# A change to a kernel

A Trainium2 kernel in raw Bass. Each change is traced through the code before it is run; then its result is given, and at the end why.

## The inputs

From the reference program:

~~~python
kernel_name = 'mk_xattn_ffn_d1_seqx_r4_b8bc81'
~~~

The reference program's inputs, by name, type and shape:

~~~text
x: float32 [8, 112, 1024]
ctx_4096: float32 [8, 375, 1024]
L0_xattn_Wq: float32 [1024, 4096]
L0_xattn_Wk: float32 [1024, 512]
L0_xattn_Wv: float32 [1024, 512]
L0_xattn_Wo: float32 [4096, 1024]
L0_ffn_gate_w: float32 [1024, 8]
L0_ffn_up_w: float32 [1024, 2048]
L0_ffn_down_w: float32 [2048, 1024]
L0_ffn_fc1_w: float32 [1024, 512]
L0_ffn_fc2_w: float32 [512, 1024]
L0_ffn_expert_w: float32 [512, 512]
L0_ffn_ln_gamma: float32 [1024]
L0_ffn_ln_beta: float32 [1024]
~~~

## The kernel

This version passes the check below. Parts that the changes do not touch are left out, as marked.

~~~python
from contextlib import ExitStack
import concourse.bass as bass
from concourse import mybir
F32 = mybir.dt.float32
F32R = mybir.dt.float32r
ALU = mybir.AluOpType
ACT = mybir.ActivationFunctionType
AX = mybir.AxisListType
P = 128
B, SQ, HID = 8, 112, 1024
SC = 375
NH, NKV, D = 32, 4, 128
G = NH // NKV
INT, LAT, NE = 2048, 512, 8
KEYS = SC + SQ
KP = 488
KT = KP // 4
# ... lines 18 to 30 stand in the diff
T_WO = T_Q + NH
T_FC1 = T_WO + NKV * NK
# ... lines 33 to 36 left out
EDGE = 4
SLAB_AT = (2 * list(range(EDGE)) + list(range(EDGE, NH - EDGE)) + 2 * list(range(NH - EDGE, NH))
           + list(range(T_WO, T_FC1)) + list(range(T_FC1 - NK, T_FC1))
           + 2 * list(range(T_FC1, T_EXP)) + list(range(T_EXP, N_SLABS)) + list(range(N_SLABS - NK, N_SLABS)))
P_Q2 = 2 * EDGE
# ... lines 42 to 55 left out
SEG1 = [g for r in range(4) for g in both("ln", r)] + weave(
    [("q", h * EDGE + m, m, h) for h in range(2) for m in range(EDGE)], {j: both("ln", 4 + j) for j in range(3)})
SEG_Q3 = [("q", P_Q3 + h * EDGE + m, NH - EDGE + m, h) for h in range(2) for m in range(EDGE)]
# ... lines 59 to 82 left out
C_SEG1 = 0
C_Q2 = C_SEG1 + len(SEG1)
C_Q3 = C_Q2 + 2 * (NH - 2 * EDGE)
C_KV = C_Q3 + len(SEG_Q3)
# ... lines 87 to 96 left out
H_SEG1 = hi_before(SEG1, 0)
H_Q2 = H_SEG1[-1]
H_Q3 = hi_before(SEG_Q3, H_Q2 + 2 * (NH - 2 * EDGE))
H_KV = H_Q3[-1]
H_SEG2 = hi_before(SEG2, H_KV + 8 * B)
H_FFN = H_SEG2[-1]
L_FFN = 2 * (LAT // P)
def xattn_ffn(nc, x, ctxT, slabs, wkv, gate, gamma, beta, out):
    with ExitStack() as top:
        def sb(name, cols, dt=F32):
            return top.enter_context(nc.sbuf_tensor(name, [P, cols], dt))
        def sem(name):
            return top.enter_context(nc.semaphore(name))
        def sems(name, n):
            return [sem(f"{name}{j}") for j in range(n)]
# ... lines 112 to 122 stand in the diff
        RC = sb("slab_split", 4 * SLAB, F32R)
        RD = sb("small_region", 2048, F32R)
        RAW = sb("slab_raw", 2 * SLAB)
        FB = sb("tile_region", 4096)
        YR = sb("y_region", NK * ROWS)
# ... lines 128 to 131 left out
        def part(t, at, n):
            return t[:, at:at + n]
        def f32(ap):
            return ap.bitcast(F32)
        def rows_hl(region, tiles):
            views, at_ = [], 0
            for first, end in PARTS:
                n = tiles * (end - first)
# ... lines 140 to 149 stand in the diff
        at = 0
        QB = [part(RB, at + s * 2 * QC, 2 * QC) for s in range(2)]
        at += 4 * QC
        KB = [part(RB, at + s * 2 * KP, 2 * KP) for s in range(2)]
        at += 4 * KP
        VB = [part(RB, at + s * 8 * D, 8 * D) for s in range(2)]
        assert at + 16 * D <= 8 * PIECE
# ... lines 157 to 165 stand in the diff
        CRAW = part(FB, 0, NK * SC).rearrange("p (k n) -> p k n", k=NK)
        PR = [part(FB, i * KP, KP) for i in range(QT)]
        XIN = [part(FB, s * HID, HID) for s in range(2)]
        XN = part(FB, 2 * HID, HID)
        BETA = part(FB, 3 * HID, HID)
        RWREP = part(FB, 0, ROWS).rearrange("p (r n) -> p r n", r=RT)
        RWB = part(FB, HID, ROWS)
        LGT = part(FB, 2 * HID, ROWS)
        RELU = part(FB, 3 * HID, 512)
        SQT = part(FB, 3 * HID + 512, 512)
        GAMMA = part(FB, 0, HID)
# ... lines 177 to 182 stand in the diff
        mv = small[:, 16:16 + 2 * RT].rearrange("p (r c) -> p r c", c=2)
        sd = small[:, 32:32 + RT]
# ... lines 185 to 197 left out
        LAST_USE.append([j for j in range(4) if order[j] is bank[5]][0])
# ... lines 199 to 201 left out
        def gb(c):
            return GB[c % 4]
        s_x = sems("x_loaded", RT)
        s_raw = sems("slab_loaded", 2)
        s_piece = sems("kv_piece_loaded", 2)
        s_ctx = sem("ctx_loaded")
# ... lines 208 to 214 stand in the diff
        s_x2st = sems("x2_stored", 2)
        s_misc = sem("gate_beta_loaded")
        s_gamma = sem("gamma_loaded")
        s_out = sems("out_stored", 2)
# ... lines 219 to 224 left out
        s_hi = sem("hi_of_group")
        s_ev = sem("group_taken")
        s_lo = sem("lo_of_tile")
        s_relu = sem("relu_done")
        s_whi = sem("slab_hi")
# ... lines 230 to 245 left out
        s_avl = sem("av_lo")
        s_zero = sem("y_zeroed")
# ... lines 248 to 252 left out
        s_o = sem("out_tile")
        top.enter_context(nc.allow_non_contiguous_dma(reason="scratch rows of 448 bytes"))
# ... lines 255 to 261 stand in the diff
            def load_slab(p, s, slab):
                sp.wait_ge(s_wlo, p - 1)
# ... lines 264 to 267 left out
            def next_slabs(p0, n):
                assert SLAB_AT[p0 + 2:p0 + n + 2] == list(range(SLAB_AT[p0 + 2], SLAB_AT[p0 + 2] + n))
                with sp.Fori(0, n // 2) as i:
                    for s in range(2):
                        load_slab(p0 + 2 + 2 * i + s, s, SLAB_AT[p0 + 2] + 2 * i + s)
            for r in range(RT):
                sp.dma_start(X7[:, r, :], x[r * P:(r + 1) * P, :]).then_inc(s_x[r], 16)
                if r in (3, 5):
                    s = (r - 3) // 2
# ... lines 277 to 300 stand in the diff
                    q_position(m + EDGE, g % 2, kv, g, C_Q2 + 2 * (m - EDGE))
            q_heads(0, EDGE, G - EDGE)
            with sp.Fori(1, NKV - 1) as kv:
                q_heads(kv, 0, G)
            sp.wait_ge(s_plo, NK)
            sp.dma_start(CRAW, ctxT[0]).then_inc(s_ctx, 16)
            q_heads(NKV - 1, 0, EDGE - 2)
# ... lines 308 to 315 stand in the diff
            next_slab(P_Q3)
            for p in range(P_Q3, P_WO):
                if p + 1 < P_WO:
                    next_slab(p + 1)
                if p == P_Q3 + EDGE:
# ... lines 321 to 334 stand in the diff
                    latents(b + 1, 1 - j)
                    sp.wait_ge(s_clo, b + 1)
# ... lines 337 to 351 stand in the diff
                        load_qk(0, u // 4, u // 4, u // 4)
                    if not more and u == 7:
                        for n in range(2):
                            load_v(n, n)
            with sp.Fori(0, B // 2 - 1) as i:
# ... lines 357 to 387 stand in the diff
            for s in range(2):
                sp.dma_start(XIN[s], x[s * P:(s + 1) * P, :]).then_inc(s_xin[s], 16)
            turns = slab_turns(SEG2)
            next_slab(P_SEG2)
            for j, g in enumerate(SEG2):
# ... lines 393 to 432 left out
        def _(pool):
            pool.memset(ident[:, :], 0.0).then_inc(s_const, 1)
            pool.memset(ones[:, :], 1.0).then_inc(s_const, 1)
# ... lines 436 to 442 stand in the diff
                pool.tensor_tensor(WS[s][1], RAWS[s], f32(WS[s][0]), ALU.subtract).then_inc(s_wlo, 1)
            def slabs_lo(p0, n):
                with pool.Fori(0, n // 2) as i:
                    for j in range(2):
                        slab_lo(p0 + 2 * i + j, 1 - j)
            def zero_pad(j):
                for l in range(2):
                    pool.memset(f32(HT[j][l][:, :, KEYS:KP]), 0.0).then_inc(s_pad, 1)
            def ctx_lo(b, j):
                pool.wait_ge(s_chi, b + 1)
                pool.tensor_tensor(HT[j][1][:, :, 0:SC], CRAW, f32(HT[j][0][:, :, 0:SC]),
                                   ALU.subtract).then_inc(s_clo, 1)
            slab_lo(0, 0)
            slabs_lo(1, P_Q3 + EDGE)
            slab_lo(P_Q3 + EDGE + 1, 1)
            pool.wait_ge(s_mm, C_Q3 + EDGE)
            pool.wait_ge(s_xt, XT_STORED)
            zero_pad(0)
            for p in range(P_Q3 + EDGE + 2, P_WO + 1):
                slab_lo(p, p % 2)
            pool.wait_ge(s_mm, C_KV)
            zero_pad(1)
            ctx_lo(1, 1)
# ... lines 466 to 473 stand in the diff
                for i in range(QT):
                    pool.wait_ge(s_rec, QT * n + i + 1)
                    pool.tensor_tensor(PR[i], PR[i], rrow[:, i:i + 1].broadcast_to([P, KP]),
# ... lines 477 to 484 stand in the diff
                slabs_lo(P_WO + 1 + kv * NK, NK)
            with pool.Fori(0, B - 1) as i:
                p_normalise((NKV - 1) * B + i + 1)
# ... lines 488 to 490 left out
            for j, g in enumerate(SEG2):
# ... lines 492 to 500 left out
        def _(act):
            def slab_hi(p, s, c):
                act.wait_ge(s_raw[s], 8 * p + 16 - 8 * s)
                act.wait_ge(s_mm, c)
                act.activation(WS[s][0], RAWS[s], ACT.Copy).then_inc(s_whi, 1)
            def next_hi(p0, n, c0):
                with act.Fori(0, n // 2) as i:
                    for s in range(2):
                        slab_hi(p0 + 1 + 2 * i + s, 1 - s, c0 + 4 * i + 2 * s)
            def hi(c, dst, src, scale=1.0):
                act.wait_ge(s_mm, c + 1)
                act.activation(dst, src, ACT.Copy, scale=scale).then_inc(s_hi, 1)
            def sqrt_var(r, n):
# ... lines 514 to 524 stand in the diff
            for r in range(2):
                sqrt_var(r, r)
            for j, g in enumerate(SEG1):
                c = C_SEG1 + j
                if g[0] == "ln":
# ... lines 530 to 532 left out
                    rows_hi(XT, r, h, c)
                    if (r, h) == (3, 1):
                        sqrt_var(4, 4)
                    if r == 1 and h == 1:
                        slab_hi(0, 0, c)
                else:
# ... lines 539 to 561 stand in the diff
            act.wait_ge(s_ev, C_Q2)
            with act.Fori(0, NK // 2 - 1) as i:
                for j in range(2):
# ... lines 565 to 572 stand in the diff
                act.activation(HT[j][0][:, :, 0:SC], CRAW, ACT.Copy).then_inc(s_chi, 1)
            for j, g in enumerate(SEG_Q3):
                _, p, m, h = g
                c = C_Q3 + j
                slab_hi(p + 1, (p + 1) % 2, c)
# ... lines 578 to 601 stand in the diff
                               accum_out=rowsum[:, i:i + 1]).then_inc(s_exp, 1)
            def attention(n, b, scores, av):
                for i in range(QT):
                    if av:
                        act.wait_ge(s_t, QT * (n - 1) + i + 1)
                        act.activation(PT[0][0:KT, :, i * P:(i + 1) * P],
                                       TB[RING[i]][0:KT, :].rearrange("p (t n) -> p t n", t=4),
                                       ACT.Copy).then_inc(s_pth, 1)
                    if scores and i >= 1:
                        exp(n, i - 1)
                if scores:
                    exp(n, QT - 1)
                if av:
                    for a in range(2):
# ... lines 616 to 622 stand in the diff
                    attention(kv * B + b + 1, b, True, True)
                next_hi(P_WO + kv * NK, NK, C_WO + kv * 2 * NK)
            with act.Fori(0, B - 1) as b:
                attention((NKV - 1) * B + b + 1, b, True, True)
            attention(NKV * B, B - 1, False, True)
# ... lines 628 to 634 left out
            for j, g in enumerate(SEG2):
# ... lines 636 to 643 left out
                if what == "exp":
                    n = PARTS[g[3]][1] - PARTS[g[3]][0]
                    act.wait_ge(s_ev, c + 1)
# ... lines 647 to 649 left out
            def up(p0, c0):
                with act.Fori(0, NK // 2) as i:
                    for s in range(2):
                        m = 2 * i + s
                        slab_hi(p0 + 1 + m, 1 - s, c0 + 2 * m)
                        for h, (first, end) in enumerate(PARTS):
                            c, n = c0 + 2 * m + h, end - first
                            act.wait_ge(s_mm, c + 1)
                            act.activation(RELU[:, 0:n], gb(C_FFN + 2 * s + h)[:, 0:n], ACT.Relu).then_inc(s_relu, 1)
                            act.wait_ge(s_ev, c + 1)
# ... lines 660 to 665 left out
            for j, g in enumerate(SEG3):
                if j in turns and turns[j] + 1 < N_POS:
                    slab_hi(turns[j] + 1, (turns[j] + 1) % 2, C_SEG3 + j + 1)
# ... lines 669 to 671 left out
        def _(dve):
# ... lines 673 to 676 left out
                dve.wait_ge(s_link, chain[0])
            def lo(c, h, dst, src, hi_of):
# ... lines 679 to 685 stand in the diff
                link(ins)
                dve.bn_aggr(mv[:, r, :], stats).then_inc(s_agg, 1)
# ... lines 688 to 691 left out
            def normalise(r, n, dst, src):
# ... lines 693 to 703 stand in the diff
            for r in range(2):
                x_stats(r)
            normalise(0, 0, X7[:, 0, :], X7[:, 0, :])
            for j, g in enumerate(SEG1):
                c = C_SEG1 + j
                if g[0] == "ln":
# ... lines 710 to 714 left out
                    rows_lo(XT, r, h, c, H_SEG1[j])
                    if (r, h) == (3, 1):
                        x_stats(4)
# ... lines 718 to 747 stand in the diff
            def max_of(n, i):
                dve.wait_ge(s_s, QT * n + i + 1)
                dve.reduce_max(negmax[:, i:i + 1], SB[RING[i]][:, 0:KEYS], AX.X, negate=True).then_inc(s_max, 1)
            def av_lo(n, b, a):
                dve.wait_ge(s_avh, 2 * n + a + 1)
                at_ = (slice(None), slice(4 * a, 4 * a + 4), bass.ds(b * SQ, SQ))
                dve.tensor_tensor(AT[1][at_], AV[a][:, 0:QH].rearrange("p (g n) -> p g n", g=4),
                                  f32(AT[0][at_]), ALU.subtract).then_inc(s_avl, 1)
            def attention(n, b, scores, av, pending=True):
                for i in range(QT):
                    if scores and i < QT - 1:
                        max_of(n, i)
                    if av and pending and i == QT - 1:
                        av_lo(n - 2, b - 1, 1)
                    if av:
                        dve.wait_ge(s_pth, QT * (n - 1) + i + 1)
                        cols = slice(i * P, (i + 1) * P)
                        dve.tensor_tensor(PT[1][0:KT, :, cols], TB[RING[i]][0:KT, :].rearrange("p (t n) -> p t n", t=4),
                                          f32(PT[0][0:KT, :, cols]), ALU.subtract).then_inc(s_ptl, 1)
                    if scores and i == 6:
                        reciprocal_sums(n, 0, 4)
                if scores:
                    max_of(n, QT - 1)
                    reciprocal_sums(n, 4, QT)
                if av:
                    av_lo(n - 1, b, 0)
            def add_to_y(c, c_static, m, h):
                dve.wait_ge(s_mm, c + 1)
                cols = slice(*PARTS[h])
                dve.tensor_tensor(Y[:, m, cols], Y[:, m, cols], gb(c_static)[:, 0:PARTS[h][1] - PARTS[h][0]],
                                  ALU.add).then_inc(s_ev, 1)
            def y_slabs(c0, c_static):
                with dve.Fori(0, NK // 2) as i:
# ... lines 781 to 788 stand in the diff
                    attention(kv * B + b + 1, b, True, True)
                av_lo(kv * B + B - 1, B - 1, 1)
                y_slabs(C_WO + kv * 2 * NK, C_WO)
            attention((NKV - 1) * B + 1, 0, True, True, False)
            with dve.Fori(1, B - 1) as b:
                attention((NKV - 1) * B + b + 1, b, True, True)
            attention(NKV * B, B - 1, False, True)
            av_lo(NKV * B - 1, B - 1, 1)
            dve.wait_ge(s_phi, 9)
            dve.tensor_tensor(GT[1][:, :, 0:NE], gate_raw[:, :].rearrange("p (k e) -> p k e", k=NK),
                              f32(GT[0][:, :, 0:NE]), ALU.subtract).then_inc(s_gs, 1)
            def x2_tile(c, r, h):
# ... lines 801 to 804 left out
                dve.tensor_tensor(XIN[r % 2][:, cols], XIN[r % 2][:, cols], gb(c)[:, :], ALU.add).then_inc(s_ev, 1)
                if h == 1:
                    dve.wait_ge(s_ev, c + 1)
                    mean_var(r, RT + r, [XIN[r % 2][:, 0:512], XIN[r % 2][:, 512:1024]])
                    normalise(r, RT + r, XN, XIN[r % 2])
            def routing_weights(c):
                dve.tensor_copy(lg, gb(c)[:, 0:RT * NE]).then_inc(s_ev, 1)
                dve.wait_ge(s_ev, c + 1)
# ... lines 813 to 819 left out
                for r in range(RT):
                    dve.tensor_scalar(RWREP[:, r, :], ones[:, :], rw[:, r:r + 1], None, ALU.mult).then_inc(s_rw, 1)
            n_lo = 0
            for j, g in enumerate(SEG2):
# ... lines 824 to 834 left out
                elif what == "logit":
                    dve.wait_ge(s_mm, c + 1)
                    dve.tensor_copy(LGT[0:NE, cols], gb(c)[0:NE, 0:n]).then_inc(s_ev, 1)
# ... lines 838 to 840 left out
                elif what == "routing":
                    cols = slice(*PARTS[g[1]])
                    dve.wait_ge(s_mm, c + 1)
                    dve.tensor_copy(RWB[:, cols], gb(c)[:, 0:cols.stop - cols.start]).then_inc(s_ev, 1)
                elif what == "exp":
                    dve.wait_ge(s_mm, c + 1)
                    dve.wait_ge(s_ev, c)
                    if n_lo:
                        dve.wait_ge(s_lo, n_lo)
                    dve.tensor_tensor(SQT[:, 0:n], gb(c)[:, 0:n], RWB[:, cols], ALU.mult).then_inc(s_ev, 1)
                    dve.wait_ge(s_hi, H_SEG2[j] + 1)
                    dve.tensor_tensor(IN[h][1][:, 4 + g[2], :], SQT[:, 0:n], f32(IN[h][0][:, 4 + g[2], :]),
                                      ALU.subtract).then_inc(s_lo, 1)
                    n_lo += 1
                elif what == "fc2":
                    dve.wait_ge(s_mm, c + 1)
                    dve.tensor_copy(Y[:, g[2], cols], gb(c)[:, 0:n]).then_inc(s_ev, 1)
            def up(f):
                with dve.Fori(0, NK // 2) as i:
                    for s in range(2):
                        for h, (first, end) in enumerate(PARTS):
# ... lines 862 to 864 left out
                            dve.scalar_tensor_tensor(out=SQT[:, 0:w], in0=gb(C_FFN + 2 * s + h)[:, 0:w], scalar=0.0,
                                                     in1=RELU[:, 0:w], op0=ALU.max, op1=ALU.mult).then_inc(s_ev, 1)
                            dve.wait_ge(s_hi, H_FFN + n + 1)
                            dve.tensor_tensor(IN[h][1][:, 2 * i + s, :], SQT[:, 0:w], f32(IN[h][0][:, 2 * i + s, :]),
                                              ALU.subtract).then_inc(s_lo, 1)
# ... lines 870 to 876 left out
            def z_out(c, r):
# ... lines 878 to 881 left out
                for h in range(2):
                    cols = slice(512 * h, 512 * h + 512)
                    dve.scalar_tensor_tensor(out=CEN[s][:, cols], in0=gb(c + h)[:, :], scalar=mv[:, r, 0:1],
                                             in1=GAMMA[:, cols], op0=ALU.subtract, op1=ALU.mult).then_inc(s_ev, 1)
                dve.wait_ge(s_ev, c + 2)
                dve.wait_ge(s_xin[s], 16 * ((RT + 1 - s) // 2 + r // 2 + 1))
                dve.scalar_tensor_tensor(out=CEN[s], in0=CEN[s], scalar=rs[:, r:r + 1], in1=XB[r],
                                         op0=ALU.mult, op1=ALU.add).then_inc(s_o, 1)
# ... lines 890 to 901 left out
        def _(pe):
            def bank_free(c):
                pe.wait_ge(s_ev, c - 3)
            def three(out_ap, w, a, first, last):
                pe.matmul(out_ap, w[0], a[0], start=first, stop=False)
                pe.matmul(out_ap, w[0], a[1], start=False, stop=False)
# ... lines 908 to 918 stand in the diff
                return AT[l][:, k, PARTS[h][0]:PARTS[h][1]]
# ... lines 920 to 931 left out
            for j, g in enumerate(SEG1):
                c = C_SEG1 + j
# ... lines 934 to 938 left out
                else:
                    _, p, m, h = g
# ... lines 941 to 955 stand in the diff
            with pe.Fori(0, B // 2) as i:
                for j in range(2):
# ... lines 958 to 961 left out
                    for u in range(8):
                        bank_free(C_KV + 8 * b + u)
                        dst = gb(C_KV + u)
# ... lines 965 to 978 left out
            def attention(n, s, loads, scores, with_av, ev):
                for i in range(QT):
                    if with_av:
                        pe.wait_ge(s_pn, QT * (n - 1) + i + 1)
                        if i < 3 and ev is not None:
                            pe.wait_ge(s_ev, ev - 3 + LAST_USE[i])
                        if i >= 3:
                            pe.wait_ge(s_ptl, QT * (n - 1) + FREED_BY[i])
                        for t in range(4):
                            last = pe.transpose(TB[RING[i]][0:KT, t * P:(t + 1) * P], PR[i][:, t * KT:(t + 1) * KT],
                                                ident[:, :])
                        last.then_inc(s_t, 1)
                    if scores:
                        if i == 0:
                            pe.wait_ge(s_qk[s], loads)
                        if i >= 3 or with_av:
                            pe.wait_ge(s_exp, QT * n + FREED_BY[i])
                        three(SB[RING[i]][:, 0:KP], [QB[s][:, l * QC + i * P:l * QC + (i + 1) * P] for l in range(2)],
                              [KB[s][:, l * KP:(l + 1) * KP] for l in range(2)], True, True).then_inc(s_s, 1)
                    if with_av:
                        if i == 3:
                            pe.wait_ge(s_v[1 - s], loads_of_v(n, s))
                            pe.wait_ge(s_avl, 1 + 2 * (n - 1))
                            if ev is not None:
                                pe.wait_ge(s_ev, ev - 3 + LAST_USE[3])
                        if i == 5:
                            pe.wait_ge(s_ptl, QT * (n - 1) + 4)
                            av(1 - s, 0, [0, 1])
                        if i == 6:
                            av(1 - s, 0, [2, 3]).then_inc(s_av, 1)
                        if i == 6:
                            pe.wait_ge(s_avl, 2 * n)
                            pe.wait_ge(s_ptl, QT * n)
                            av(1 - s, 1, range(4)).then_inc(s_av, 1)
# ... lines 1013 to 1020 stand in the diff
                        n = kv * B + 2 * i + j + 1
                        attention(n, 1 - j, loads_of_qk(n, 1 - j), True, True,
                                  C_WO + kv * 2 * NK if j == 0 else None)
                with pe.Fori(0, NK // 2) as i:
                    for s in range(2):
                        m = 2 * i + s
                        pe.wait_ge(s_wlo, P_WO + kv * NK + m + 1)
                        for h in range(2):
                            pe.wait_ge(s_avl, 2 + 2 * B * kv + (10, 2 * B)[h])
                            product(s, of_attention, h, 0, G, 0, C_WO + kv * 2 * NK + 2 * m + h, C_WO + 2 * s + h)
# ... lines 1031 to 1038 left out
            for j, g in enumerate(SEG2):
# ... lines 1040 to 1042 left out
                if what == "wo":
                    pe.wait_ge(s_avl, 2 + 2 * B * (NKV - 1) + (10 if j == 0 else 2 * B))
                    product(g[1] % 2, of_attention, g[3], 0, G, 0, c, c)
                elif what == "y":
                    if g[2] == 0:
                        pe.wait_ge(s_ev, ev_of["wo", int(g[1] >= 4)])
# ... lines 1049 to 1053 left out
                elif what == "fc1":
                    pe.wait_ge(s_ev, ev_of["n", g[3]])
                    product(g[1] % 2, of_parts(X2), g[3], 0, NK, 0, c, c)
                elif what == "logit":
                    pe.wait_ge(s_gs, 1)
                    pe.wait_ge(s_ev, ev_of["n", g[3]])
# ... lines 1060 to 1064 left out
                elif what == "logitT":
                    bank_free(c)
                    pe.wait_ge(s_ev, ev_of["logit", 1])
# ... lines 1068 to 1078 left out
                elif what == "exp":
                    pe.wait_ge(s_ev, ev_of["fc1", g[3]])
# ... lines 1081 to 1100 left out
            for j, g in enumerate(SEG3):
# ... lines 1102 to 1107 left out
                else:
                    if g[2] == 0:
                        pe.wait_ge(s_ev, ev_of["down", int(g[1] >= 4)])
# ... lines 1111 to 1144 left out
~~~

## The check

Each version is built for the chip and then run in the instruction-level simulator with its race detector on. The run must end, and the outputs must be finite and agree with the reference within bounds. A version can fail by a data race, a semaphore race, a deadlock, NaN or inf, wrong values, a read of memory that it has not written, or a refusal by the build. The simulator fills memory that was never written with NaN and refuses most reads of bytes that still belong to an earlier tile.

## Change 1, to the kernel above

~~~diff
--- before.py
+++ after.py
@@ -18,13 +18,15 @@
 ROWS = B * SQ
 RT = ROWS // P
 PARTS = ((0, 4 * P), (4 * P, ROWS))
+HALF = ROWS // 2
 NK = HID // P
 QC = G * SQ
 QT = QC // P
 QH = QC // 2
 SLAB = NK * P
 SCALE = float(D) ** -0.5
-XT_STORED = 16 * NK * 4
+XT_STORED = 16 * NK * 2
+PAIRS = NH // 2
 FREE = 16
 EPS = 1e-5
 T_Q = 0
@@ -112,11 +114,11 @@
         def dram(name, shape):
             return nc.dram_tensor(name, shape, F32).ap()
         xt_d = dram("xt_scratch", (P, 2, NK, ROWS))
-        q_d = dram("q_scratch", (NKV, P, 2, G, ROWS))
+        q_d = dram("q_scratch", (NKV, P, B, 2, QC))
         k_d = dram("k_scratch", (NKV, B, P, 2 * KP))
-        v_d = dram("v_scratch", (NKV, B, KT, 2, 4, D))
+        v_d = dram("v_scratch", (NKV, B, P, 8 * D))
         k_f = k_d.rearrange("h b p c -> (h b) p c")
-        v_f = v_d.rearrange("h b p l t d -> (h b) p (l t d)")
+        v_f = v_d.rearrange("h b p c -> (h b) p c")
         x2_d = dram("x2_beta_scratch", (ROWS, HID))
         RA = sb("act_region", 2 * 2 * NK * KP, F32R)
         RB = sb("mid_region", 16384, F32R)
@@ -140,10 +142,13 @@
                 views.append([part(region, at_ + l * n, n).rearrange("p (k n) -> p k n", k=tiles) for l in range(2)])
                 at_ += 2 * n
             return views
-        XT = rows_hl(RA, NK)
+        XT_AT = 2 * NK * KP
+        XT = [part(RA, h * XT_AT, 2 * NK * HALF).rearrange("p (l k n) -> p l k n", l=2, k=NK) for h in range(2)]
+        XT_ACROSS = part(RA, 3 * P, 2 * (XT_AT - 3 * P)).rearrange("p (h m) -> p h m", h=2)[:, :, 0:2 * NK * HALF].rearrange(
+            "p h (l k n) -> p l k h n", l=2, k=NK)[:, :, :, :, 0:HALF - 3 * P]
         AT = [part(RA, l * NK * ROWS, NK * ROWS).rearrange("p (g n) -> p g n", g=G) for l in range(2)]
-        HT = [[part(RA, (2 * j + l) * NK * KP, NK * KP).rearrange("p (k n) -> p k n", k=NK)
-               for l in range(2)] for j in range(2)]
+        HTA = [part(RA, 2 * j * NK * KP, 2 * NK * KP).rearrange("p (l k n) -> p l k n", l=2, k=NK) for j in range(2)]
+        HT = [[HTA[j][:, l] for l in range(2)] for j in range(2)]
         IN = rows_hl(RA, NK)
         PIECE = 2 * 512
         WKV = [[part(RB, (2 * j + l) * PIECE, PIECE) for l in range(2)] for j in range(8)]
@@ -157,9 +162,8 @@
         PT = [part(RB, 8 * PIECE + l * 4 * QC, 4 * QC).rearrange("p (t n) -> p t n", t=4) for l in range(2)]
         X2 = rows_hl(RB, NK)
         WS = [[part(RC, (2 * s + l) * SLAB, SLAB) for l in range(2)] for s in range(2)]
-        KVST = [[part(RD, (2 * s + l) * 512, 512) for l in range(2)] for s in range(2)]
-        QSTV = [part(RD, s * 1024, 1024).rearrange("p (l n) -> p l n", l=2) for s in range(2)]
-        KVSTV = QSTV
+        KST = [[part(RD, (2 * s + l) * 512, 512) for l in range(2)] for s in range(2)]
+        KSTV = [part(RD, s * 1024, 1024).rearrange("p (l n) -> p l n", l=2) for s in range(2)]
         GT = [part(RD, l * NK * P, NK * P).rearrange("p (k n) -> p k n", k=NK) for l in range(2)]
         RAWS = [part(RAW, s * SLAB, SLAB) for s in range(2)]
         PRAW = [part(FB, j * PIECE, PIECE) for j in range(2)]
@@ -177,6 +181,9 @@
         CEN = [part(FB, (2 + s) * HID, HID) for s in range(2)]
         XB = [part(FB, HID, HID)] + [f32(part(RD, s * HID, HID)) for s in range(2)]
         XB += XB[0:2] + RAWS
+        QST = [part(YR, s * 4 * ROWS, 4 * ROWS).bitcast(F32R).rearrange("p (b l g n) -> p b l g n", b=B, l=2, g=2)
+               for s in range(2)]
+        VST = part(YR, 0, 8 * NKV * D).bitcast(F32R).rearrange("p (h l t d) -> p h l t d", h=NKV, l=2, t=4)
         X7 = YR[:, :].rearrange("p (r n) -> p r n", r=RT)
         Y = YR[:, :].rearrange("p (k n) -> p k n", k=NK)
         stats = small[:, 0:12]
@@ -208,7 +215,8 @@
         s_lat = sems("latents_loaded", 2)
         s_xt = sem("xt_stored")
         s_qst = sems("q_stored", 2)
-        s_kvst = sems("kv_stored", 2)
+        s_kst = sems("k_stored", 2)
+        s_vst = sem("v_stored")
         s_qk = sems("qk_loaded", 2)
         s_v = sems("v_loaded", 2)
         s_xin = sems("x_again", 2)
@@ -255,7 +263,20 @@
         block = top.enter_context(nc.Block())
         def piece(j, l):
             return RB[:, bass.ds((2 * j + l) * PIECE, PIECE)]
+        def q_half(slot, l, gg, h):
+            return QST[slot][:, 4 * h:4 * h + 4, l, gg, :]
+        def batches(t):
+            return t[:, 0:HALF].rearrange("p (b n) -> p b n", b=4)
+        def row_bank(xt, r, c):
+            if xt is XT and r == 3:
+                return gb(c)[:, :].rearrange("p (k h n) -> p k h n", k=4, h=2)
+            return gb(c)[:, :].rearrange("p (k n) -> p k n", k=4)
         def row_tile(xt, l, r, h):
+            if xt is XT and r == 3:
+                return XT_ACROSS[:, l, 4 * h:4 * h + 4]
+            if xt is XT:
+                first = r * P - (r > 3) * HALF
+                return XT[r // 4][:, l, 4 * h:4 * h + 4, first:first + P]
             return xt[r // 4][l][:, 4 * h:4 * h + 4, (r % 4) * P:(r % 4 + 1) * P]
         @block.sync
         def _(sp):
@@ -277,24 +298,24 @@
                     sp.dma_start(RAWS[s], slabs[s]).then_inc(s_raw[s], 16)
             for j in range(2):
                 sp.dma_start(PRAW[j], wkv[j]).then_inc(s_piece[j], 16)
-            def store_q(kv, g, h, c, slot):
+            def store_pair(kv, g, c, slot):
                 sp.wait_ge(s_ev, c + 1)
-                first, end = PARTS[h]
-                sp.dma_start(q_d[kv, :, :, g, first:end],
-                             f32(QSTV[slot][:, :, 0:end - first])).then_inc(s_qst[slot], 16)
-            def store_q_of(segment, c0, p):
+                sp.dma_start(q_d[kv, :, :, :, g * SQ:(g + 2) * SQ].rearrange("p b l c -> p (b l) c"),
+                             part(YR, slot * 4 * ROWS, 4 * ROWS).rearrange("p (b c) -> p b c", b=2 * B)
+                             ).then_inc(s_qst[slot], 16)
+            def store_pair_of(segment, c0, p):
                 for j, g in enumerate(segment):
-                    if g[0] == "q" and g[1] == p:
-                        store_q(g[2] // G, g[2] % G, g[3], c0 + j, g[1] % 2)
+                    if g[0] == "q" and g[1] == p and g[2] % 2 == 1 and g[3] == 1:
+                        store_pair(g[2] // G, g[2] % G - 1, c0 + j, g[2] // 2 % 2)
             next_slab(0)
             for p in range(2 * EDGE):
                 if p + 1 < 2 * EDGE:
                     next_slab(p + 1)
-                store_q_of(SEG1, C_SEG1, p)
-            def q_position(p, s, m_hi, m_lo, c):
+                store_pair_of(SEG1, C_SEG1, p)
+            def q_position(p, s, kv, g, c):
                 load_slab(p + 2, s, p + 2 - EDGE)
-                for h in range(2):
-                    store_q(m_hi, m_lo, h, c + h, h)
+                if g % 2 == 1:
+                    store_pair(kv, g - 1, c + 1, g // 2 % 2)
             def q_heads(kv, first, n):
                 for g in range(first, first + n):
                     m = kv * G + g
@@ -308,8 +329,8 @@
             for g in range(EDGE - 2, G - EDGE):
                 m = (NKV - 1) * G + g
                 next_slab(m + EDGE)
-                for h in range(2):
-                    store_q(NKV - 1, g, h, C_Q2 + 2 * (m - EDGE) + h, h)
+                if g % 2 == 1:
+                    store_pair(NKV - 1, g - 1, C_Q2 + 2 * (m - EDGE) + 1, g // 2 % 2)
             def latents(b, j):
                 for l in range(2):
                     sp.dma_start(f32(HT[j][l][:, :, SC:KEYS]), xt_d[:, l, :, bass.ds(b * SQ, SQ)]).then_inc(s_lat[j], 16)
@@ -321,14 +342,12 @@
                     sp.wait_ge(s_mm, C_Q3 + EDGE)
                     sp.wait_ge(s_xt, XT_STORED)
                     latents(0, 0)
-                store_q_of(SEG_Q3, C_Q3, p)
+                store_pair_of(SEG_Q3, C_Q3, p)
             def load_qk(kv, b, n, s):
-                for l in range(2):
-                    sp.dma_start(f32(QB[s])[:, l * QC:(l + 1) * QC].rearrange("p (g c) -> p g c", g=G),
-                                 q_d[kv, :, l, :, bass.ds(b * SQ, SQ)]).then_inc(s_qk[s], 16)
+                sp.dma_start(f32(QB[s]).rearrange("p (l c) -> p l c", l=2), q_d[kv, :, b, :, :]).then_inc(s_qk[s], 16)
                 sp.dma_start(f32(KB[s]), k_f[n]).then_inc(s_qk[s], 16)
             def load_v(n, s):
-                sp.dma_start(f32(VB[s])[0:KT, :], v_f[n]).then_inc(s_v[s], 16)
+                sp.dma_start(f32(VB[s]), v_f[n]).then_inc(s_v[s], 16)
             def kv_batch(b, j, more):
                 if more:
                     sp.wait_ge(s_mm, C_KV + 8 * b)
@@ -337,15 +356,14 @@
                     sp.dma_start(CRAW, ctxT[b + 1]).then_inc(s_ctx, 16)
                 for u in range(8):
                     s = u % 2
-                    sp.wait_ge(s_ev, C_KV + 8 * b + u + 1)
+                    if u < 4 or u == 7:
+                        sp.wait_ge(s_ev, C_KV + 8 * b + u + 1)
                     if u < 4:
                         sp.dma_start(k_d[u, b].rearrange("p (l c) -> p l c", l=2),
-                                     f32(KVSTV[s][:, :, 0:KP])).then_inc(s_kvst[s], 16)
-                    else:
-                        for l in range(2):
-                            sp.dma_start(v_d[:, b, :, l, u - 4, :].rearrange("h p d -> p h d"),
-                                         f32(KVST[s][l])[0:KT, :].rearrange("p (h d) -> p h d", h=NKV)
-                                         ).then_inc(s_kvst[s], 16)
+                                     f32(KSTV[s][:, :, 0:KP])).then_inc(s_kst[s], 16)
+                    if u == 7:
+                        sp.dma_start(v_d[:, b].rearrange("h p c -> p h c"),
+                                     part(YR, 0, 8 * NKV * D).rearrange("p (h c) -> p h c", h=NKV)).then_inc(s_vst, 16)
                     if not more and u == 3:
                         sp.wait_ge(s_mm, C_WO - 4)
                     if not more and u in (3, 5):
@@ -357,31 +375,33 @@
                 for j in range(2):
                     kv_batch(2 * i + j, j, True)
             kv_batch(B - 2, 0, True)
+            sp.wait_ge(s_vst, FREE + 16 * (B - 1))
             for s in range(2):
-                sp.wait_ge(s_qst[s], FREE + 16 * NH)
-                sp.wait_ge(s_kvst[s], FREE + 16 * (B - 1) * (2 + 4))
+                sp.wait_ge(s_qst[s], FREE + 16 * PAIRS // 2)
+                sp.wait_ge(s_kst[s], FREE + 16 * (B - 1) * 2)
             kv_batch(B - 1, 1, False)
+            sp.wait_ge(s_vst, FREE + 16 * B)
             for s in range(2):
-                sp.wait_ge(s_kvst[s], FREE + 16 * B * (2 + 4))
+                sp.wait_ge(s_kst[s], FREE + 16 * B * 2)
             def attention_loads(kv, b, n, s):
                 sp.wait_ge(s_s, QT * n)
                 load_qk(kv, b, n + 1, 1 - s)
                 sp.wait_ge(s_av, 2 * n)
                 load_v(n + 1, 1 - s)
-            def loads_of_steps(kv, b0, n_steps):
+            def loads_of_steps(kv, n_steps):
                 with sp.Fori(0, n_steps // 2) as i:
                     for j in range(2):
-                        b = b0 + 2 * i + j
+                        b = 2 * i + j
                         attention_loads(kv, b + 2, kv * B + b + 1, 1 - j)
             with sp.Fori(0, NKV - 1) as kv:
-                loads_of_steps(kv, 0, B - 2)
+                loads_of_steps(kv, B - 2)
                 for j in range(2):
                     attention_loads(kv + 1, j, kv * B + B - 1 + j, 1 - j)
                 with sp.Fori(0, NK // 2) as i:
                     for s in range(2):
                         p = P_WO + 2 + kv * NK + 2 * i + s
                         load_slab(p, s, T_WO + 2 + kv * NK + 2 * i + s)
-            loads_of_steps(NKV - 1, 0, B - 2)
+            loads_of_steps(NKV - 1, B - 2)
             sp.wait_ge(s_t, QT * NKV * B)
             sp.dma_start(BETA, beta.partition_broadcast(P)).then_inc(s_misc, 16)
             sp.dma_start(gate_raw[:, :], gate).then_inc(s_misc, 16)
@@ -436,7 +456,7 @@
             pool.wait_ge(s_const, 2)
             pool.affine_select(out=ident[:, :], in_=ident[:, :], compare_op=ALU.not_equal, fill=1.0, base=0,
                                pattern=[[-1, P]], channel_multiplier=1).then_inc(s_const, 1)
-            for n, (free, count) in enumerate([*((q, FREE) for q in (*s_qst, *s_kvst)), (s_avl, 2)]):
+            for n, (free, count) in enumerate([*((q, FREE) for q in (*s_qst, *s_kst, s_vst)), (s_avl, 2)]):
                 pool.memset(small[:, 212 + n:213 + n], 0.0).then_inc(free, count)
             def slab_lo(p, s):
                 pool.wait_ge(s_whi, p + 1)
@@ -466,8 +486,6 @@
             with pool.Fori(1, B // 2) as i:
                 for j in range(2):
                     ctx_lo(2 * i + j, j)
-            pool.wait_ge(s_ev, C_SEG1 + len(SEG1))
-            pool.memset(YR[:, :], 0.0).then_inc(s_zero, 1)
             pool.wait_ge(s_clo, B)
             pool.memset(FB[:, 0:QT * KP].rearrange("p (i c) -> p i c", i=QT)[:, :, KEYS:KP], 0.0).then_inc(s_zero, 1)
             def p_normalise(n):
@@ -477,8 +495,10 @@
                                        ALU.mult).then_inc(s_pn, 1)
             p_normalise(0)
             for s in range(2):
-                pool.wait_ge(s_kvst[s], FREE + 16 * B * (2 + 4))
+                pool.wait_ge(s_kst[s], FREE + 16 * B * 2)
             pool.memset(f32(RD[:, :]), 0.0).then_inc(s_gz, 1)
+            pool.wait_ge(s_vst, FREE + 16 * B)
+            pool.memset(YR[:, :], 0.0).then_inc(s_zero, 1)
             with pool.Fori(0, NKV - 1) as kv:
                 with pool.Fori(0, B) as i:
                     p_normalise(kv * B + i + 1)
@@ -514,11 +534,10 @@
                 act.wait_ge(s_agg, n + 1)
                 act.activation(sd[:, r:r + 1], mv[:, r, 1:2], ACT.Sqrt, bias=eps_ap).then_inc(s_sd, 1)
             def rows_hi(xt, r, h, c):
-                hi(c, row_tile(xt, 0, r, h), gb(c)[:, :].rearrange("p (k n) -> p k n", k=4))
-            def q_hi(c, c_static, h, slot, freed):
-                act.wait_ge(s_qst[slot], FREE + freed)
-                n = PARTS[h][1] - PARTS[h][0]
-                hi(c, QSTV[slot][:, 0, 0:n], gb(c_static)[:, 0:n], SCALE)
+                hi(c, row_tile(xt, 0, r, h), row_bank(xt, r, c))
+            def q_hi(c, c_static, h, gg, slot, stored):
+                act.wait_ge(s_qst[slot], FREE + 16 * stored)
+                hi(c, q_half(slot, 0, gg, h), batches(gb(c_static)), SCALE)
             eps_ap = small[:, 208:209]
             act.wait_ge(s_link, 1)
             turns = slab_turns(SEG1)
@@ -539,23 +558,22 @@
                     _, p, m, h = g
                     if p == 0:
                         slab_hi(1, 1, c)
-                    q_hi(c, c, h, p % 2, 16 * (p // 2))
+                    q_hi(c, c, h, m % 2, m // 2 % 2, m // 4)
                     if j in turns:
                         slab_hi(turns[j] + 1, (turns[j] + 1) % 2, c + 1)
-            def q_positions(i):
+            def q_pair(i, j):
                 for s in range(2):
-                    c = C_Q2 + 4 * i + 2 * s
-                    slab_hi(P_Q2 + 2 * i + s + 1, 1 - s, c)
+                    c = C_Q2 + 8 * i + 4 * j + 2 * s
+                    slab_hi(P_Q2 + 4 * i + 2 * j + s + 1, 1 - s, c)
                     for h in range(2):
-                        q_hi(c + h, C_Q2 + 2 * s + h, h, h, 16 * EDGE + 32 * i + 16 * s)
+                        q_hi(c + h, C_Q2 + 2 * s + h, h, s, j, EDGE // 4 + i)
             def q_with_piece(i, j, more):
                 k = 2 * i + j
                 act.wait_ge(s_piece[j], 16 * (i + 1))
                 act.activation(piece(k, 0), PRAW[j], ACT.Copy).then_inc(s_phi, 1)
-                for h, (first, end) in enumerate(PARTS):
-                    for l in range(2):
-                        act.dma_start(xt_d[:, l, k, first:end], f32(XT[h][l][:, k, :])).then_inc(s_xt, 16)
-                q_positions(k)
+                for h in range(2):
+                    act.dma_start(xt_d[:, :, k, h * HALF:(h + 1) * HALF], f32(XT[h][:, :, k, :])).then_inc(s_xt, 16)
+                q_pair(i, j)
                 if more:
                     act.wait_ge(s_plo, k + 1)
                     act.dma_start(PRAW[j], wkv[k + 2]).then_inc(s_piece[j], 16)
@@ -565,8 +583,9 @@
                     q_with_piece(i, j, True)
             for j in range(2):
                 q_with_piece(NK // 2 - 1, j, False)
-            with act.Fori(NK, (NH - 2 * EDGE) // 2) as i:
-                q_positions(i)
+            with act.Fori(NK // 2, (NH - 2 * EDGE) // 4) as i:
+                for j in range(2):
+                    q_pair(i, j)
             def ctx_hi(b, j, c):
                 act.wait_ge(s_ctx, 16 * (b + 1))
                 act.wait_ge(s_mm, c)
@@ -578,24 +597,29 @@
                 if j == EDGE:
                     act.wait_ge(s_xt, XT_STORED)
                     ctx_hi(0, 0, c)
-                q_hi(c, c, h, p % 2, 16 * (NH - EDGE + (j // 2)))
-            def kv_hi(b, j, before, more):
+                q_hi(c, c, h, m % 2, m // 2 % 2, m // 4)
+            def v_heads(t):
+                return t[0:KT, :].rearrange("p (h d) -> p h d", h=NKV)
+            def kv_hi(b, j, more):
                 if more:
                     ctx_hi(b + 1, 1 - j, C_KV + 8 * b)
                 for u in range(8):
-                    s, c = u % 2, C_KV + u
-                    p, n = (P, KP) if u < 4 else (KT, 512)
-                    act.wait_ge(s_kvst[s], FREE + before + [0, 0, 16, 16, 32, 32, 64, 64][u])
-                    hi(C_KV + 8 * b + u, KVST[s][0][0:p, 0:n], gb(c)[0:p, 0:n])
+                    c = C_KV + 8 * b + u
+                    if u < 4:
+                        act.wait_ge(s_kst[u % 2], FREE + 32 * b + 16 * (u // 2))
+                        hi(c, KST[u % 2][0][:, 0:KP], gb(C_KV + u)[:, 0:KP])
+                    else:
+                        act.wait_ge(s_vst, FREE + 16 * b)
+                        hi(c, VST[0:KT, :, 0, u - 4, :], v_heads(gb(C_KV + u)))
             for s in range(2):
-                act.wait_ge(s_qst[s], FREE + 16 * NH)
+                act.wait_ge(s_qst[s], FREE + 16 * PAIRS // 2)
             act.wait_ge(s_link, 1)
             act.activation(small[:, 209:210], eps_ap, ACT.Exp)
             with act.Fori(0, B // 2 - 1) as i:
                 for j in range(2):
-                    kv_hi(2 * i + j, j, (2 * i + j) * 96, True)
-            kv_hi(B - 2, 0, (B - 2) * 96, True)
-            kv_hi(B - 1, 1, (B - 1) * 96, False)
+                    kv_hi(2 * i + j, j, True)
+            kv_hi(B - 2, 0, True)
+            kv_hi(B - 1, 1, False)
             def exp(n, i):
                 act.wait_ge(s_max, QT * n + i + 1)
                 act.activation(PR[i][:, 0:KEYS], SB[RING[i]][:, 0:KEYS], ACT.Exp, bias=negmax[:, i:i + 1],
@@ -616,7 +640,7 @@
                         act.wait_ge(s_av, 2 * (n - 1) + a + 1)
                         act.activation(AT[0][:, 4 * a:4 * a + 4, bass.ds(b * SQ, SQ)],
                                        AV[a][:, 0:QH].rearrange("p (g n) -> p g n", g=4), ACT.Copy).then_inc(s_avh, 1)
-            act.wait_ge(s_zero, 2)
+            act.wait_ge(s_zero, 1)
             attention(0, 0, True, False)
             with act.Fori(0, NKV - 1) as kv:
                 with act.Fori(0, B) as b:
@@ -679,7 +703,7 @@
                 dve.wait_ge(s_hi, h + 1)
                 dve.tensor_tensor(dst, src, f32(hi_of), ALU.subtract).then_inc(s_ev, 1)
             def rows_lo(xt, r, h, c, nh):
-                lo(c, nh, row_tile(xt, 1, r, h), gb(c)[:, :].rearrange("p (k n) -> p k n", k=4), row_tile(xt, 0, r, h))
+                lo(c, nh, row_tile(xt, 1, r, h), row_bank(xt, r, c), row_tile(xt, 0, r, h))
             def mean_var(r, n, halves):
                 for h in range(2):
                     ins = dve.bn_stats(stats[:, 6 * h:6 * h + 6], halves[h])
@@ -693,11 +717,10 @@
                 reciprocal_sd(r, n)
                 dve.tensor_scalar(dst, src, mv[:, r, 0:1], rs[:, r:r + 1], ALU.subtract, ALU.mult).then_inc(s_xn, 1)
             link(dve.memset(small[:, 208:209], EPS))
-            def q_lo(nh, c_static, h, slot):
-                n = PARTS[h][1] - PARTS[h][0]
+            def q_lo(nh, c_static, h, gg, slot):
                 dve.wait_ge(s_hi, nh + 1)
-                dve.scalar_tensor_tensor(out=QSTV[slot][:, 1, 0:n], in0=gb(c_static)[:, 0:n], scalar=SCALE,
-                                         in1=f32(QSTV[slot][:, 0, 0:n]), op0=ALU.mult, op1=ALU.subtract).then_inc(s_ev, 1)
+                dve.scalar_tensor_tensor(out=q_half(slot, 1, gg, h), in0=batches(gb(c_static)), scalar=SCALE,
+                                         in1=f32(q_half(slot, 0, gg, h)), op0=ALU.mult, op1=ALU.subtract).then_inc(s_ev, 1)
             def x_stats(r):
                 dve.wait_ge(s_x[r], 16)
                 mean_var(r, r, [X7[:, r, 0:512], X7[:, r, 512:1024]])
@@ -718,30 +741,32 @@
                         normalise(4, 4, X7[:, 4, :], X7[:, 4, :])
                 else:
                     _, p, m, h = g
-                    q_lo(H_SEG1[j], c, h, p % 2)
-            def q_positions(i):
+                    q_lo(H_SEG1[j], c, h, m % 2, m // 2 % 2)
+            def q_pair(i, j):
                 for s in range(2):
                     for h in range(2):
-                        q_lo(H_Q2 + 4 * i + 2 * s + h, C_Q2 + 2 * s + h, h, h)
+                        q_lo(H_Q2 + 8 * i + 4 * j + 2 * s + h, C_Q2 + 2 * s + h, h, s, j)
             with dve.Fori(0, NK // 2) as i:
                 for j in range(2):
                     k = 2 * i + j
                     dve.wait_ge(s_phi, k + 1)
                     dve.tensor_tensor(piece(k, 1), PRAW[j], f32(piece(k, 0)), ALU.subtract).then_inc(s_plo, 1)
-                    q_positions(k)
-            with dve.Fori(NK, (NH - 2 * EDGE) // 2) as i:
-                q_positions(i)
+                    q_pair(i, j)
+            with dve.Fori(NK // 2, (NH - 2 * EDGE) // 4) as i:
+                for j in range(2):
+                    q_pair(i, j)
             for j, g in enumerate(SEG_Q3):
-                q_lo(H_Q3[j], C_Q3 + j, g[3], g[1] % 2)
+                q_lo(H_Q3[j], C_Q3 + j, g[3], g[2] % 2, g[2] // 2 % 2)
                 if j == EDGE:
                     dve.wait_ge(s_chi, 1)
                     dve.tensor_tensor(HT[0][1][:, :, 0:SC], CRAW, f32(HT[0][0][:, :, 0:SC]),
                                       ALU.subtract).then_inc(s_clo, 1)
             with dve.Fori(0, B) as b:
-                for u in range(8):
-                    s = u % 2
-                    p, n = (P, KP) if u < 4 else (KT, 512)
-                    lo(None, H_KV + 8 * b + u, KVST[s][1][0:p, 0:n], gb(C_KV + u)[0:p, 0:n], KVST[s][0][0:p, 0:n])
+                for u in range(4):
+                    lo(None, H_KV + 8 * b + u, KST[u % 2][1][:, 0:KP], gb(C_KV + u)[:, 0:KP], KST[u % 2][0][:, 0:KP])
+                for t in range(4):
+                    lo(None, H_KV + 8 * b + 4 + t, VST[0:KT, :, 1, t, :],
+                       gb(C_KV + 4 + t)[0:KT, :].rearrange("p (h d) -> p h d", h=NKV), VST[0:KT, :, 0, t, :])
             def reciprocal_sums(n, first, end):
                 dve.wait_ge(s_exp, QT * n + end)
                 dve.reciprocal(rrow[:, first:end], rowsum[:, first:end]).then_inc(s_rec, end - first)
@@ -781,8 +806,8 @@
                     for s in range(2):
                         for h in range(2):
                             add_to_y(c0 + 4 * i + 2 * s + h, c_static + 2 * s + h, 2 * i + s, h)
+            attention(0, 0, True, False)
             dve.wait_ge(s_zero, 2)
-            attention(0, 0, True, False)
             with dve.Fori(0, NKV - 1) as kv:
                 attention(kv * B + 1, 0, True, True, False)
                 with dve.Fori(1, B) as b:
@@ -908,11 +933,13 @@
                 return pe.matmul(out_ap, w[1], a[0], start=False, stop=last)
             def product(s, acts, h, k0, nk, w0, c, c_static):
                 bank_free(c)
-                n = PARTS[h][1] - PARTS[h][0]
+                n = HALF if acts is of_xt else PARTS[h][1] - PARTS[h][0]
                 for k in range(nk):
                     w = [WS[s][l][:, (w0 + k) * P:(w0 + k + 1) * P] for l in range(2)]
                     last = three(gb(c_static)[:, 0:n], w, [acts(l, k0 + k, h) for l in range(2)], k == 0, k == nk - 1)
                 last.then_inc(s_mm, 1)
+            def of_xt(l, k, h):
+                return XT[h][:, l, k, :]
             def of_parts(tiles):
                 return lambda l, k, h: tiles[h][l][:, k, :]
             def of_attention(l, k, h):
@@ -941,15 +968,15 @@
                     if m == 0:
                         pe.wait_ge(s_ev, 8 if h == 0 else c)
                     slab_split(p)
-                    product(p % 2, of_parts(XT), h, 0, NK, 0, c, c)
+                    product(p % 2, of_xt, h, 0, NK, 0, c, c)
             with pe.Fori(0, (NH - 2 * EDGE) // 2) as i:
                 for s in range(2):
                     pe.wait_ge(s_wlo, P_Q2 + 2 * i + s + 1)
                     for h in range(2):
-                        product(s, of_parts(XT), h, 0, NK, 0, C_Q2 + 4 * i + 2 * s + h, C_Q2 + 2 * s + h)
+                        product(s, of_xt, h, 0, NK, 0, C_Q2 + 4 * i + 2 * s + h, C_Q2 + 2 * s + h)
             for j, (_, p, m, h) in enumerate(SEG_Q3):
                 slab_split(p)
-                product(p % 2, of_parts(XT), h, 0, NK, 0, C_Q3 + j, C_Q3 + j)
+                product(p % 2, of_xt, h, 0, NK, 0, C_Q3 + j, C_Q3 + j)
             pe.wait_ge(s_plo, 8)
             def wkv(which, k, l, first, n):
                 return WKV[which * 4 + k // 2][l][:, (k % 2) * 512 + first:(k % 2) * 512 + first + n]
@@ -1013,8 +1040,8 @@
             def loads_of_v(n, s):
                 return 8 * (n + 1) if s == 1 else 8 * n
             def loads_of_qk(n, s):
-                return 24 * (n + 1) if s == 1 else 24 * (n + 2)
-            attention(0, 0, 48, True, False, None)
+                return 16 * (n + 1) if s == 1 else 16 * (n + 2)
+            attention(0, 0, 32, True, False, None)
             with pe.Fori(0, NKV - 1) as kv:
                 with pe.Fori(0, B // 2) as i:
                     for j in range(2):
~~~

### Trace

1. Hunks in order.
   - `HALF` = 448, `XT_STORED` = 256 and `PAIRS` = 16 are set.
   - `q_d` becomes (kv, P, b, l, QC) and `v_d` gets 128 partitions.
   - `XT` becomes two halves of 448 rows in RA, with `XT_ACROSS` for row tile 3. `HTA` is a view of the same bytes as `HT`.
   - `KST` stays in RD. `QST` and `VST` move into YR, over `X7` and `Y`.
   - `s_kvst` is split into `s_kst` and `s_vst`.
   - Helpers `q_half`, `batches`, `row_bank` and a new `row_tile` appear.
   - SP stores q by pairs and V once a batch. `load_qk` is two DMAs.
   - Pool has a sixth free-memset, and the YR memset moves after `p_normalise(0)`.
   - ACT and DVE get `q_pair` and `kv_hi` with new waits. The `s_zero` waits change.
   - PE gets `of_xt` and load counts of 16 and 32.

2. XT geometry. `XT_AT` = 2·8·488 = 7808. `XT[0]` is RA 0..7167 and `XT[1]` is 7808..14975; RA has 15616 columns. `XT_ACROSS` starts at 384 with a span of 14848, so m = 7424 and its h = 1 starts at 384+7424 = 7808, exactly `XT[1]`. At h = 0, n in 0..63 is column 384+n of each (l,k) block. Tile 3 (rows 384..511) splits 64 and 64, which agrees with `"p (k h n)"`, 4·2·64 = 512. For r = 4, `first` = 512-448 = 64; for r = 6 it is 320, ending at 448. The operand has three free dims (steps 448, 7424, 1), within a 3-D tensor_tensor pattern, and 7424 fits the 16-bit step the Trainium skill's SBUF page names. Geometry is sound.

3. Are rows present when PE reads a half? Head 0, h = 0 waits `s_ev` 8: tiles 0..3, both column halves, hi and lo. That covers rows 0..447. For h = 1, m = 0 the wait is `c`, everything earlier, which includes tiles 4..6. Both are covered. `n = HALF if acts is of_xt` gives 448 columns, inside one bank.

4. Does QST in YR trample X7? `QST[0]` is YR 0..3583 and `QST[1]` is 3584..7167. X7 row r is 1024r..1024r+1023. Offset within a slot is b·448 + l·224 + g·112.
   - m = 0, h = 0 touches 0..1791, rows 0 and 1, already transposed.
   - m = 2, h = 0 touches 3584..5375, rows 3, 4 and part of 5. ACT's `hi` waits `s_mm` c+1, so every earlier PE group has ended. The weave keys 0, 1, 2 carry ln 4, 5, 6; whether each is inserted before or after its item, ln 4 and ln 5 precede item 2. The body of `weave` is left out.
   - h = 1 on slot 1 touches 5376..7167, rows 5 and 6. It follows all ln groups.
   DVE's in-place normalise of those rows comes before the PE transposes. The row most exposed is 6, and no h = 0 write reaches it.

5. Pair counts. `q_hi` waits `FREE + 16*stored`. SEG1: m//4 = 0. Q2, first trip i=0, j=0: heads 4 and 5, slot 0, stored 1, meaning the pair (0,1). Middle i=3, j=1: heads 18 and 19, slot 1, stored 4: pairs (2,3), (6,7), (10,11), (14,15). Last i=5, j=1: heads 26 and 27, stored 6. Q3: heads 28..31, stored 7, with pairs 0..13 giving 7 a slot. Bank index C_Q2+2s+h agrees with c mod 4, since 8i+4j vanishes. DVE uses the same index from H_Q2. Pieces: k = 2i+j runs 0..7, then i = 4, 5 alone; 24 heads in all.

6. Does SP issue those stores in time? SEG1 stores at p = 5 (m = 1, slot 0) and p = 7 (m = 3, slot 1), each after `s_ev` of the h = 1 group. `q_position` stores at odd g, with c+1 the h = 1 group; slot g//2%2 equals m//2%2 because kv·8 is a multiple of 4. The tail loop covers g = 2, 3 and stores (26,27) before P_Q3. ACT for heads 8 and 9 needs the pair (4,5), whose SP position is preceded only by a slab load that waits for slab 9's lo. No cycle appears.

7. Store layout: source `"p (b c)"` with b = 16, c = 224 is (b l)(g n), and the destination merges b (step 1792) with l (step 896), which is legal. `load_qk` then reads [P, 2, 896] into `QB`, heads at 112-column steps, as PE expects.

8. XT store and its reuse. Two DMAs per k, eight k: 16·16 = 256 = `XT_STORED`. ACT first waited `s_ev, C_Q2`, so the lo parts exist. HT[0] covers 0..7807 and is written after `s_mm` C_Q3+4 (all h = 0 products) and `s_xt`; h = 1 still reads from 7808 up. Disjoint.

9. K staging: slot u%2, wait FREE + 32b + 16(u//2), two stores a slot a batch. At b = 7, u = 3: 16+224+16, that is fifteen stores. SP waits FREE+224 before the last batch and has issued exactly 14 a slot. Fine.

10. V staging: VST is YR 0..4095, order h, l, t, d. ACT waited `s_qst` 16+128 on both slots, so the q stores have read it. Only partitions 0..121 are written, yet the DMA takes 128: is that a read of unwritten bytes? Partitions 122..127 hold old q data, written by the QST slots over the whole range 0..7167. They go to `v_d` and on to VB, where they fill rows beyond the `KT` keys; the av helper itself is left out, but VB rows beyond KT were unfilled in the passing code too, so only 0:KT can feed it. Each V overwrite waits FREE+16b, and DVE follows through `s_hi`. SP's wait at u = 7 covers u = 4..6 because `s_ev` rises in DVE order.

11. The u = 5 load has lost its wait. `load_qk(0,1,1,1)` writes RB below 5536, the K weights' area; `s_mm, C_WO - 4` at u = 3 already ends their use. VB spans 5536..7583, also K weights. The batches read were stored before the earlier `s_vst` and `s_kst` waits.

12. Zeroing order. The FB pads are zeroed first (s_zero 1, which ACT waits for), then `p_normalise(0)`, then RD, then YR (2). DVE runs `attention(0, 0, ...)` before waiting 2, so `s_rec` is supplied and pool advances. A DVE wait placed ahead of that would have stalled; it is placed after. YR's memset waits for all V stores, and the q stores are ordered through ACT, DVE and SP. Y is first touched by `y_slabs`, later. Increment 2 cannot precede ACT's wait for 1, since `s_rec` depends on ACT's exp.

13. PE counts: two DMAs give 32 a load; n = 0: 32; n = 1: 16·2 = 32; n = 2: 16·4 = 64. These match. The final attention call on PE is left out. `s_vst`'s FREE increment comes before any DMA increment because ACT waits for FREE first.

14. Pool now also memsets `small` column 217. The width of `small` is left out, as is whether 217 serves another purpose; `s_avl` moved there from 216. One more semaphore is small against the 256 on the core, of which some are reserved.

15. Weighing: no fault is found in the printed lines. The riskiest new access is `QST[1]` over X7 rows 3..5 at head 2, closed by `act.wait_ge(s_mm, c + 1)` with the h = 0 range ending at 5375. What remains uncertain is column 217 and the hidden `weave`. The forecast is a pass.

Verdict before the run: it passes the check (chance of passing: 86 in 100).

### Result

The version passed the check. It also gave the right result on a Trainium2 chip.

## Why change 1 passed

A near version failed with a data race:

~~~text
RaceCondition: Single-core race (core 0)
WRITE(y_region) without proper synchronization with prior op READ(y_region) which is PE instruction #121, but this WRITE is only synchronized with PE instructions through #120.
Prior Instruction I-4021 :  PE Matmult wait:S[group_taken]>=12 out=[dt.float32@bank5_set:[[512, 128], [1, 128]]] in=[dt.float32@ident_set:[[128, 128], [1, 128]], dt.float32@y_region_set+6144:[[7168, 128], [1, 128]]] start_tensor_calc=True stop_tensor_calc=True is_transpose=True tile_size=(128, 128) tile_position=(0, 0) 
[cut]
~~~

From that version to this one (the hunks that bear on the fault; 13 others are left out):

~~~diff
--- before.py
+++ after.py
@@ -181,5 +182,5 @@
         XB = [part(FB, HID, HID)] + [f32(part(RD, s * HID, HID)) for s in range(2)]
         XB += XB[0:2] + RAWS
-        QST = [part(YR, s * 4 * ROWS, 4 * ROWS).bitcast(F32R).rearrange("p (l b g n) -> p l b g n", l=2, b=B, g=2)
+        QST = [part(YR, s * 4 * ROWS, 4 * ROWS).bitcast(F32R).rearrange("p (b l g n) -> p b l g n", b=B, l=2, g=2)
                for s in range(2)]
         VST = part(YR, 0, 8 * NKV * D).bitcast(F32R).rearrange("p (h l t d) -> p h l t d", h=NKV, l=2, t=4)
@@ -264,10 +265,17 @@
             return RB[:, bass.ds((2 * j + l) * PIECE, PIECE)]
         def q_half(slot, l, gg, h):
-            return QST[slot][:, l, 4 * h:4 * h + 4, gg, :]
+            return QST[slot][:, 4 * h:4 * h + 4, l, gg, :]
         def batches(t):
             return t[:, 0:HALF].rearrange("p (b n) -> p b n", b=4)
+        def row_bank(xt, r, c):
+            if xt is XT and r == 3:
+                return gb(c)[:, :].rearrange("p (k h n) -> p k h n", k=4, h=2)
+            return gb(c)[:, :].rearrange("p (k n) -> p k n", k=4)
         def row_tile(xt, l, r, h):
+            if xt is XT and r == 3:
+                return XT_ACROSS[:, l, 4 * h:4 * h + 4]
             if xt is XT:
-                return XT[l][:, 4 * h:4 * h + 4, r * P:(r + 1) * P]
+                first = r * P - (r > 3) * HALF
+                return XT[r // 4][:, l, 4 * h:4 * h + 4, first:first + P]
             return xt[r // 4][l][:, 4 * h:4 * h + 4, (r % 4) * P:(r % 4 + 1) * P]
         @block.sync
~~~

The tightest place is a query head overwriting `X7` rows inside `YR` before PE has transposed them. In the near version `QST` was `"p (l b g n)"`. Head 2, h = 0 wrote its low part to slot 1 at 3584 + 1792 + 224b + n. For b = 3 that is 6048..6159, reaching columns 6144..6159 of row 6.

The failing PE read is at `y_region_set+6144` and waits `S[group_taken]>=12`. By `bank_free(c)` this is group 15, the first of row tile 6. Groups 0..14 hold 12 transpose groups of 4 and 3 products of 24 matmuls, 120 instructions, matching "only synchronized with PE instructions through #120". The message leaves the WRITE unnamed; it is likely DVE's `q_lo` for head 2. Its order rests on `act.wait_ge(s_mm, c + 1)` for group 14, passed on through `s_hi`.

Now `"p (b l g n)"` with `QST[slot][:, 4 * h:4 * h + 4, l, gg, :]` puts both parts of batches 0..3 in the first half of the slot. Head 2, h = 0 ends at column 5263, in row 5, whose transposes are groups 12 and 13. The rule comes from the code and the message: in this kernel a staging write is ordered only behind the PE groups that the semaphore waits before it cover, directly or passed on as through `s_hi`.

The trace in hindsight. The forecast was right. Step 4 decided it: it compared the staging range with the `X7` rows and found that no h = 0 write reaches row 6. Two ranges there are too wide: "m = 0, h = 0 touches 0..1791" and "m = 2, h = 0 touches 3584..5375". Head 0 ends at 3·448 + 224 + 111 = 1679; 1791 is the end with head 1. Head 2 has gg = 0 and ends at 3584 + 3·448 + 224 + 111 = 5263; 5375 is the end with head 3. The finding stands. Step 4 allowed for the left-out `weave`; the near message places tile 6 after head 2. Steps 10 and 13 rested on the left-out av helper and last PE attention call, and step 14 on the left-out width and use of `small`. The passing run leaves no fault showing from these in the simulator, and the result on the chip was right too.

To carry over. When staging is overlaid on a region still being consumed, compute the exact columns each early write touches under the new dimension order, and match each against the last reader group its wait covers.
